# A change to a kernel

A Trainium2 kernel in raw Bass. Each change is traced through the code before it is run; then its result is given, and at the end why.

## The inputs

From the reference program:

~~~python
kernel_name = 'mk_seq_postln_d2_jaxref_r4_8a5948'
~~~

The reference program's inputs, by name, type and shape:

~~~text
L0_attn_x: float32 [4, 1024, 256]
L0_attn_Wq: float32 [256, 256]
L0_attn_Wk: float32 [256, 256]
L0_attn_Wv: float32 [256, 512]
L0_attn_Wg: float32 [256, 512]
L0_attn_Wgk1: float32 [256, 16]
L0_attn_Wgk2: float32 [16, 256]
L0_attn_bgk2: float32 [256]
L0_attn_Wo: float32 [512, 256]
L0_attn_rms_w: float32 [128]
L0_ffn_ln_gamma: float32 [256]
L0_ffn_ln_beta: float32 [256]
L0_ffn_router_w: float32 [8, 256]
L0_ffn_gate_up_w: float32 [8, 1536, 256]
L0_ffn_down_w: float32 [8, 256, 768]
L0_ffn_shared_gate_up_w: float32 [512, 256]
L0_ffn_shared_down_w: float32 [256, 256]
L1_attn_Wq: float32 [512, 256]
L1_attn_bq: float32 [512]
L1_attn_Wk: float32 [512, 256]
L1_attn_bk: float32 [512]
L1_attn_Wv: float32 [256, 256]
L1_attn_bv: float32 [256]
L1_attn_Wo: float32 [256, 256]
L1_attn_bo: float32 [256]
L1_attn_head_norm_w: float32 [16, 16]
L1_attn_lq1: float32 [16, 16]
L1_attn_lk1: float32 [16, 16]
L1_attn_lq2: float32 [16, 16]
L1_attn_lk2: float32 [16, 16]
L1_ffn_Wr: float32 [256, 8]
L1_ffn_Wi: float32 [8, 256, 256]
L1_ffn_Wo: float32 [8, 256, 256]
~~~

## The kernel

This version passes the check below. Parts that the changes do not touch are left out, as marked.

~~~python
from collections import namedtuple
from contextlib import ExitStack
import numpy as np
import concourse.bass as bass
from concourse import mybir
F32 = mybir.dt.float32
BF16 = mybir.dt.bfloat16
F32R = mybir.dt.float32r
I32 = mybir.dt.int32
U32 = mybir.dt.uint32
NT = 71
ALU = mybir.AluOpType
ACT = mybir.ActivationFunctionType
AX = mybir.AxisListType.X
HALF = (0, 1)
# ... lines 16 to 18 left out
        self.sem, self.n = sem, 0
    def on(self, ins):
        ins.then_inc(self.sem, 1)
        self.n += 1
        return self.n
# ... lines 24 to 34 left out
def mm3(e, o, lh, ll, rh, rl, start, stop):
    e.matmul(o, lh, rh, start=start, stop=False)
    e.matmul(o, lh, rl, start=False, stop=False)
    return e.matmul(o, ll, rh, start=False, stop=stop)
# ... lines 39 to 43 left out
        first = n if i == 0 else first
# ... lines 45 to 51 left out
    return e.activation(dst, tmp, ACT.Exp, scale=-0.5)
def layernorm_apply(e, K, tiles, outs):
    return [e.tensor_scalar(o, t, K.MV[:, i, 0:1], K.RS[:, i:i + 1], ALU.subtract, ALU.mult)
# ... lines 55 to 60 stand in the diff
    S = GLA(K.banks[0])
    sb = lambda n, s, d=F32: ctx.enter_context(nc.sbuf_tensor(n, s, d))
# ... lines 63 to 72 left out
    GAM, BET, RW = sb("GAM", [128, 256]), sb("BET", [128, 256]), sb("RW", [128, 2, 8])
# ... lines 74 to 78 left out
    GA, GE, GG = sb("GA", [128, 1024]), sb("GE", [128, 1024]), sb("GG", [128, 1024])
# ... lines 80 to 84 left out
    AT = sb("AT", [128, 16, 128])
    SG = sb("SG", [128, 4, 512])
# ... lines 87 to 92 stand in the diff
    xt_ld, xs_ld, xs_st = (S.g_xt0, S.g_xt1), (S.g_xs0, S.g_xs1), (S.g_st0, S.g_st1)
    nth = lambda t: 16 * (t // 2 + 1)
    ctx.close()
    turned = [list(range(8))]
    for t in range(8):
        turned.append([turned[-1][r] for r in (2, 5, 6, 3, 4, 1, 7, 0)])
    def sp(e):
# ... lines 100 to 105 left out
        for d, n in ((TRI, "c_tri"), (MSK, "c_msk"), (RMS, "rms"), (WO, "wo0")):
            e.dma_start(d[:], A[n]).then_inc(S.g_ld_tri, 16)
        e.dma_start(XTS[1][:].rearrange("p k b s -> p (k b) s"), A["xt"][1]).then_inc(S.g_xt1, 16)
        for t in HALF:
# ... lines 110 to 120 stand in the diff
                e.dma_start(x_out[:, :, u, :], XS[u % 2][:]).then_inc(xs_st[u % 2], 16)
# ... lines 122 to 127 left out
    def pool(e):
        for d, z in ((XG, 1.0), (QG, 0.0), (KZ, 0.0), (AT, 0.0), (ST8, 0.0)):
            e.memset(d[:], z).then_inc(S.g_cleared, 1)
        for t in range(9):
# ... lines 132 to 146 left out
            if t > 0:
# ... lines 148 to 151 left out
                e.wait_ge(own.pool.sem, n)
                e.tensor_tensor(nav[:, :, u, :], nav[:, :, u, :], BET[:].unsqueeze(1).to_broadcast([128, 4, 256]), ALU.add).then_inc(S.nr, 1)
# ... lines 154 to 159 stand in the diff
            if t == 0:
                e.wait_ge(S.g_xt0, 16)
                e.activation(XTH[:], XTS[0][:], ACT.Copy).then_inc(S.xhi, 1)
# ... lines 163 to 198 left out
            if t < 8:
                for h in HALF:
# ... lines 201 to 205 left out
                    e.activation(EP[:, h, :], PS[:, kb, :], ACT.Exp).then_inc(S.ep, 1)
# ... lines 207 to 212 stand in the diff
                        e.wait_ge(S.pe_kz, 2 * t + p + 1)
# ... lines 214 to 223 left out
            if t < 8:
# ... lines 225 to 230 left out
                if t < 7:
                    e.wait_ge(xt_ld[(t + 1) % 2], nth(t + 1))
                    e.wait_ge(S.pe_g, 4 * t + 4)
                    e.activation(XTH[:], XTS[(t + 1) % 2][:], ACT.Copy).then_inc(S.xhi, 1)
            if t > 0:
# ... lines 236 to 241 stand in the diff
                        if t > 0:
                            e.wait_ge(S.yy, 4 * t)
                        if b + hd:
                            e.wait_ge(own.act.sem, n)
                        n = own.act.on(e.activation(SQ[:], PS[:, bank[(3, 4, 7, 0)[b]], 128 * hd:128 * hd + 128], ACT.Square, accum_out=SS[:, 4 * b + hd:4 * b + hd + 1]))
# ... lines 247 to 253 stand in the diff
            xu = [XS[u % 2][:, b, :] for b in QUAD]
# ... lines 255 to 294 left out
            if t < 8:
                for h in HALF:
                    for p in HALF:
                        i = 2 * h + p
                        dst = AT[:].rearrange("p (b g) s -> p b g s", b=4)[:, 2 * p:2 * p + 2, 2 * h:2 * h + 2, :]
# ... lines 300 to 305 left out
                        for j in HALF:
# ... lines 307 to 312 stand in the diff
                    n = own.dve.on(a)
                e.wait_ge(own.dve.sem, n)
# ... lines 315 to 327 left out
            if t < 8:
                for c in HALF:
                    if c == 1 and t > 0:
                        turn_out()
                    for h in HALF:
                        for b in QUAD:
# ... lines 334 to 338 left out
                            else:
# ... lines 340 to 345 stand in the diff
                        e.wait_ge(S.sr, t + 1)
# ... lines 347 to 526 left out
    def done(e):
        e.wait_ge(S.lg, 8)
        e.wait_ge(S.nr, 8)
# ... lines 530 to 535 stand in the diff
        self.e, self.step, self.n = e, step, 0
    def wait(self):
        if self.n:
            self.e.wait_ge(self.step.sem, self.n)
    def put(self, ins):
        self.n = self.step.on(ins)
        return self.n
    def tt(self, o, x, y, op):
        self.wait()
        return self.put(self.e.tensor_tensor(o, x, y, op))
# ... lines 546 to 566 left out
    v.put(v.e.scalar_tensor_tensor(out=C.PB[:], in0=C.OH[:], scalar=-2.0, in1=C.PB[:], op0=ALU.mult, op1=ALU.add))
    top(C.M2, C.LG, C.R1)
def choice(sb, tag):
    t = [sb(n + tag, [128, 32, 8]) for n in ("LG", "PB", "OH", "T8")] + [sb(n + tag, [128, 32]) for n in ("M1", "M2", "R1")]
# ... lines 571 to 577 stand in the diff
    sb = lambda n, s, d=F32: ctx.enter_context(nc.sbuf_tensor(n, s, d))
    NALL = K.NALL
# ... lines 580 to 594 stand in the diff
    C = choice(sb, "a")
    t8 = lambda m: m.rearrange("p (t e) -> p t e", e=8)
# ... lines 597 to 603 stand in the diff
# ... lines 604 to 612 left out
    def sp(e):
        leave(e, K, before)
        for d, n in ((SLT, "c_slt"), (CNT, "c_cnt")):
# ... lines 616 to 623 stand in the diff
        residual(1)
        expert(0)
        expert(1)
# ... lines 627 to 635 stand in the diff
                e.wait_ge(xr_st[t % 2], nth(t))
                residual(t + 2)
            for x in {0: (2,), 1: (3, 4), 4: (5,), 5: (6,)}.get(t, ()):
                if x == 5:
                    e.wait_ge(S.pe_idx, 1)
# ... lines 641 to 647 stand in the diff
    def pool(e):
        leave(e, K, before)
        e.memset(ONE[:], 1.0).then_inc(S.m_one, 1)
# ... lines 651 to 658 left out
    def act(e):
        leave(e, K, before)
        def turned(t):
            for k in HALF:
                e.wait_ge(S.pe_snt, 2 * t + k + 1)
                if t > 0:
                    e.wait_ge(S.pe_sup, 4 * t)
                e.activation(SNT[:, k, :], PS[:, k, :], ACT.Copy).then_inc(S.snt, 1)
        def hidden(t):
            for n, f in enumerate((1, 0)):
                e.wait_ge(S.pe_sup, 4 * t + 2 * n + 1)
                if 2 * t + n:
                    e.wait_ge(S.shs, 2 * t + n)
                e.activation(SU, PS[:, 2 + 2 * f, :], ACT.Silu).then_inc(S.ssu, 1)
# ... lines 673 to 677 left out
        e.wait_ge(S.lgs, 1)
# ... lines 679 to 684 stand in the diff
        for t in range(1, 7):
            turned(t + 1)
# ... lines 687 to 692 stand in the diff
                e.wait_ge(S.pe_ht, s)
# ... lines 694 to 705 stand in the diff
        def hidden(t):
            for n, f in enumerate((1, 0)):
                e.wait_ge(S.pe_sup, 4 * t + 2 * n + 2)
                e.wait_ge(S.ssu, 2 * t + n + 1)
                if t > 0:
                    e.wait_ge(S.pe_sdn, 2 * t)
                e.tensor_tensor(SHS[:, f, :], PS[:, 3 + 2 * f, :], SU, ALU.mult).then_inc(S.shs, 1)
        def added(t):
            for p in HALF:
                e.wait_ge(S.pe_sdn, 2 * t + p + 1)
                e.wait_ge(xr_ld[t % 2], nth(t))
                e.tensor_tensor(XR[t % 2][:, 2 * p:2 * p + 2, :], XR[t % 2][:, 2 * p:2 * p + 2, :],
                                PS[:, 2 + p, :].rearrange("p (b d) -> p b d", b=2), ALU.add).then_inc(S.sxa, 1)
        v.red(C.M1[:], K.LGA[:], ALU.max)
        v.wait()
        e.tensor_tensor(C.LG[:], K.LGA[:], UP8(C.M1[:]), ALU.subtract).then_inc(S.lgs, 1)
        e.wait_ge(S.probs, 1)
        choose_after(v, K, C)
# ... lines 724 to 729 stand in the diff
# ... lines 730 to 747 left out
        v.put(e.scalar_tensor_tensor(out=POS, in0=BT[:].unsqueeze(1).to_broadcast([128, 32, 8]), scalar=128.0, in1=POS, op0=ALU.mult, op1=ALU.add))
# ... lines 749 to 768 left out
        def index():
# ... lines 770 to 773 left out
            e.wait_ge(S.half, 2)
            e.tensor_copy(IDX[:], IDH[:]).then_inc(S.idx, 1)
        def experts():
# ... lines 777 to 785 stand in the diff
            v.wait()
            v.put(e.reciprocal(GT[0][:], GT[1][:]))
# ... lines 788 to 802 left out
        added(4)
        experts()
# ... lines 805 to 820 stand in the diff
                if s > 0:
# ... lines 822 to 830 stand in the diff
                    e.wait_ge(y_st[(s - 1) % 2], nth(s - 3))
                e.tensor_copy(YI[(s - 1) % 2][:], PS[:, 3 * ((s - 1) % 2) + 2, 0:256]).then_inc(S.yo, 1)
    def pe(e):
# ... lines 834 to 839 stand in the diff
                    e.wait_ge(S.snt, 2 * t - 1 + k)
# ... lines 841 to 865 left out
        def number_rows():
            e.wait_ge(S.hots, 2)
            for i in range(64):
                k, t = i // 32, i % 32
# ... lines 870 to 875 stand in the diff
        e.wait_ge(S.chosen, 1)
# ... lines 877 to 890 left out
        def turn_rows(s):
            e.wait_ge(K.gathered[(s + 2) % 3], 16 * (s // 3 + 1))
            if s > 1:
                e.wait_ge(S.xit, s - 1)
            for k in HALF:
                a = e.transpose(PS[:, 6 + s % 2, 128 * k:128 * k + 128], XI[(s + 2) % 3][:, 128 * k:128 * k + 128], idn[:])
            a.then_inc(S.pe_xt, 1)
# ... lines 898 to 914 stand in the diff
                for i in range(6):
                    a = e.transpose(PS[:, b1 + i // 4, 128 * (i % 4):128 * (i % 4) + 128], HI[:, 128 * i:128 * i + 128], idn[:])
                a.then_inc(S.pe_ht, 1)
# ... lines 918 to 926 stand in the diff
                e.wait_ge(S.ht, s)
# ... lines 928 to 941 left out
F16 = mybir.dt.float16
# ... lines 943 to 954 left out
def rope(nc, A, K, PS, D, own, before):
    ctx = ExitStack()
    S = ROPE(K.banks[0])
    sb = lambda n, s, d=F32: ctx.enter_context(nc.sbuf_tensor(n, s, d))
    X, GT, PI = K.X, K.GT, K.PI
# ... lines 960 to 973 left out
    MW, MB, RW, BD, CQ = (sb(n, [128, 2]) for n in ("MW", "MB", "RTW", "BD", "CQ"))
# ... lines 975 to 982 left out
    place = lambda i: (i // 8, i // 2 % 2, i % 2, i // 4 % 2)
# ... lines 984 to 1054 left out
        def high(i):
            e.wait_ge(S.r_sum, 2 * i + 2)
            if i >= NP:
                e.wait_ge(pp_st[i % NP], 16 * (i // NP))
            e.activation(PP[i % NP][:, 0, :, :], TT[i % NP][:, 0:2, :], ACT.Copy).then_inc(S.r_hi, 1)
# ... lines 1060 to 1121 left out
        def low(i):
            e.wait_ge(S.r_hi, i + 1)
            e.tensor_tensor(PP[i % NP][:, 1, :, :], TT[i % NP][:, 0:2, :], PP[i % NP][:, 0, :, :], ALU.subtract).then_inc(S.r_lo, 1)
# ... lines 1125 to 1243 left out
    return namedtuple("Stage", "pe dve act pool sp done")(pe, dve, act, pool, sp, done)
# ... lines 1245 to 1251 stand in the diff
    S = ATT(K.banks[1])
    s4 = lambda n, s, d=F32: keep.enter_context(nc.sbuf_tensor(n, s, d))
    sb = lambda n, s, d=F32: ctx.enter_context(nc.sbuf_tensor(n, s, d))
    X = K.X
    NE = 4
# ... lines 1257 to 1262 left out
    OT = s4("OT", [128, 1024])
    OA = [s4(f"OA{i}", [128, 8, 256]) for i in range(2)]
    OB = s4("OB", [128, 8, 256])
# ... lines 1266 to 1268 left out
    MS, ML = s4("MS", [128, 128]), s4("ML", [128, 128])
    QS = [sb(f"QS{i}", [128, 2, 1024], F16) for i in range(4)]
    KS = [sb(f"KS{i}", [128, 2, 1024], F16) for i in range(4)]
    VP = [sb(f"VP{i}", [128, 8, 288]) for i in range(2)]
    E = sb("E", [128, NE, 4, 512])
# ... lines 1274 to 1278 left out
    qk_ld = (S.a_qk0, S.a_qk1, S.a_qk2, S.a_qk3)
# ... lines 1280 to 1292 stand in the diff
    order = []
    def turn(key, sem, value):
        n = len(order)
        turns[key] = (2 * (n % 2), order[n - 2] if n > 1 else None)
        order.append((sem, value))
    for w in range(-2, 32):
        for s in range(24):
            if w + 2 < 32 and s in unit_of:
# ... lines 1301 to 1307 stand in the diff
                if s == 9:
# ... lines 1309 to 1320 left out
    pairs_free = order[-2:]
    pv = lambda k: PS[:, k:k + 2, :]
    flat2 = lambda k: pv(k).rearrange("p k s -> p (k s)")
    singles = (4, 5, 6)
    def span(m):
        p, kt = blocks[m % 12]
        q0 = max(128 * kt, 512 * p)
# ... lines 1328 to 1370 left out
    def pool(e):
# ... lines 1372 to 1409 left out
        for w in range(32):
            for s in range(24):
                m = 12 * w + s // 2
                p, kt, q0, n = span(m)
# ... lines 1414 to 1420 stand in the diff
                    add_heads(w - 1)
# ... lines 1422 to 1444 left out
    def act(e):
# ... lines 1446 to 1454 left out
        def put_rows(v):
# ... lines 1456 to 1462 left out
            e.activation(MT[:], PS[0:32, kb, 0:128], ACT.Copy, scale=-1.0 / MAXUNIT).then_inc(S.mhi, 1)
        for w in range(-2, 32):
            for s in range(24):
# ... lines 1466 to 1487 stand in the diff
                if w >= 8 and w % 8 == 0 and s == 23:
# ... lines 1489 to 1495 left out
            if w < 0:
# ... lines 1497 to 1509 stand in the diff
        if v > 1:
# ... lines 1511 to 1523 left out
        kb, _ = turns["out", b, q]
# ... lines 1525 to 1622 left out
    def pe(e):
        before.done(e)
        def products(m, half):
            w = m // 12
            b, g = w // 8, w % 8
            p, kt, q0, n = span(m)
            if half == 0:
                if kt == 0:
                    if p == 1:
                        e.wait_ge(S.ot0, w + 1)
                    elif w > 0:
                        e.wait_ge(S.ot1, w)
# ... lines 1635 to 1644 stand in the diff
                a = e.matmul(PS[32 * jj:32 * jj + 32, 7, 512 - n + c0:512 - n + c1], VP[b % 2][:, kt, 17 * hd:17 * hd + 32],
                             E[:, m % NE, jj, c0:c1], start=kt == 0 and half == 0, stop=True, skip_group_check=True)
            if c1 == n:
                a.then_inc(S.pe_av, 1)
        def maximum(v, s):
            parts = units[unit_of[s]]
# ... lines 1651 to 1655 left out
# ... lines 1656 to 1662 stand in the diff
                    e.matmul(PS[:, kb + x, 0:n * len(parts)].rearrange("p (z s) -> p z s", s=n)[:, :, n - 128:n], IDB[:],
# ... lines 1664 to 1675 left out
        for w in range(-2, 32):
            for s in range(24):
                if w + 2 < 32 and s in unit_of:
                    maximum(w + 2, s)
# ... lines 1680 to 1701 stand in the diff
                    if s == 9:
                        pe_join(e, b)
                    if s in (12, 17):
# ... lines 1705 to 1716 stand in the diff
def mix(nc, A, K, PS, D, own, out, at, keep):
    S = MIX(K.banks[2])
    T = at.S
    X, OA, OB = K.X, at.OA, at.OB
    sb = lambda n, s, d=F32: keep.enter_context(nc.sbuf_tensor(n, s, d))
# ... lines 1722 to 1734 left out
    kinds = []
# ... lines 1736 to 1738 left out
    for i, (what, n, k) in enumerate(kinds):
        freed = (S.tx, 2 * n + k + 1) if what == "x" else (S.clo, n + 1)
        uses[what, n, k] = (4 + i % 3, i)
        kinds[i] = freed
# ... lines 1743 to 1749 stand in the diff
        for x in range(8):
            e.dma_start(WI[:, x], A["wi"][x]).then_inc(S.x_ld_w, 16)
# ... lines 1752 to 1758 left out
        def turned(n, k):
            bank, _ = uses["x", n, k]
            xf = XF[n % 2]
            c = slice(512 * n, 512 * n + 512)
            e.wait_ge(S.pe_tx, 2 * n + k + 1)
            if k == 0:
                if n > 1:
                    e.wait_ge(S.pe_lg2, n - 1)
                    e.wait_ge(S.zlo, n - 1)
                else:
                    e.wait_ge(T.pe_pj, 6)
            e.activation(xf[:, k, :], PS[:, bank, :], ACT.Copy).then_inc(S.tx, 1)
            if k == 1:
                e.wait_ge(S.tx, 2 * n + 2)
                e.activation(ZH[:, :, c], xf, ACT.Copy).then_inc(S.zhi, 1)
# ... lines 1774 to 1798 left out
        def turned(n):
            c = slice(512 * n, 512 * n + 512)
            e.wait_ge(S.zhi, n + 1)
            e.tensor_tensor(ZL[:, :, c], XF[n % 2], ZH[:, :, c].bitcast(F32), ALU.subtract).then_inc(S.zlo, 1)
# ... lines 1803 to 1869 left out
        def turned(n, k):
            bank, _ = uses["x", n, k]
            e.wait_ge(*free_of(("x", n, k)))
            e.wait_ge(T.xd, n + 1)
            for i in QUAD:
                a = e.transpose(PS[:, bank, 128 * i:128 * i + 128], X[:, 4 * n + i, 128 * k:128 * k + 128], idn[:])
            a.then_inc(S.pe_tx, 1)
# ... lines 1877 to 1925 left out
def program(nc, A, out):
    with ExitStack() as ctx:
        PS = ctx.enter_context(nc.psum_tensor("PS", [128, 8, 512], F32))
        sb = lambda n, s, d=F32, c=ctx: c.enter_context(nc.sbuf_tensor(n, s, d))
        small = dict(IDN=sb("IDN", [128, 128]), EPS=sb("EPS", [128, 4]), ST=sb("ST", [128, 4, 6]), MV=sb("MV", [128, 4, 2]),
                     LV=sb("LV", [128, 4]), RS=sb("RS", [128, 4]), IREV=sb("IREV", [128, 8]), SCL=sb("SCL", [128, 1]),
# ... lines 1932 to 1944 stand in the diff
        st_gla = gla(nc, A, K, PS, D, own)
        st_moe = moe(nc, A, K, PS, D, own, st_gla)
        first.close()
        K = K._replace(X=sb("X", [128, 32, 256]))
        st_rope = rope(nc, A, K, PS, D, own, st_moe)
        late = ExitStack()
        st_att, parts = attention(nc, A, K, PS, D, own, st_rope, late)
# ... lines 1952 to 1975 left out
def layout(inputs):
# ... lines 1977 to 1992 left out
# ... lines 1993 to 2006 stand in the diff
# ... lines 2007 to 2016 left out
    row = np.arange(128) // 2 % 8
# ... lines 2018 to 2040 left out
~~~

## The check

Each version is built for the chip and then run in the instruction-level simulator with its race detector on. The run must end, and the outputs must be finite and agree with the reference within bounds. A version can fail by a data race, a semaphore race, a deadlock, NaN or inf, wrong values, a read of memory that it has not written, or a refusal by the build. The simulator fills memory that was never written with NaN and refuses most reads of bytes that still belong to an earlier tile.

## Change 1, to the kernel above

~~~diff
--- before.py
+++ after.py
@@ -55,6 +55,7 @@
             for i, (t, o) in enumerate(zip(tiles, outs))]
 GLA = group("""g_ld_first g_ld_w g_ld_tri g_ld_out g_xt0 g_xt1 g_xs0 g_xs1 g_st0 g_st1 g_nst g_cleared
     pe_x1 pe_qk pe_g2 pe_v pe_yt pe_tri pe_wo pe_at pe_kz pe_g pe_ob pe_sk pe_o pe_nt pe_lg
+    g_ws g_wst wphi wplo
     xhi xlo whi wlo xg ga gg vv yt ep em qg kd kg at kz sga sg ss sr yy xa mv1 rs1 mv2 rs2 n2 nr ntt lg""")
 def gla(nc, A, K, PS, D, own):
     ctx = ExitStack()
@@ -87,6 +88,7 @@
     Y, YT = sb("Y", [128, 4, 512]), sb("YT", [128, 16, 128])
     ST8 = sb("S", [128, 2, 2, 4, 128])
     SQ = sb("SQ", [128, 128])
+    WIN, WPH, WPL = sb("WIN", [128, 1536]), sb("WPH", [128, 1536], F16), sb("WPL", [128, 1536], F16)
     SS, SL, SR = sb("SS", [128, 16]), sb("SL", [128, 16]), sb("SR", [128, 16])
     raw = {n: (Y if n in "qv" else YT)[:].rearrange("p a b -> p (a b)")[:, c:c + 2 * w].rearrange("p (k w) -> p k w", k=2)
            for n, c, w in (("q", 0, 256), ("k", 0, 256), ("v", 1024, 512), ("g", 1024, 512))}
@@ -110,11 +112,27 @@
             e.dma_start(XS[t][:], x_in[:, :, t, :]).then_inc(xs_ld[t], 16)
         for d, n in ((GAM, "gam"), (BET, "bet"), (RW, "rw")):
             e.dma_start(d[:], A[n]).then_inc(S.g_ld_out, 16)
+        def weights(c):
+            if c > 0:
+                e.wait_ge(S.wplo, c)
+            e.dma_start(WIN[:], A["we"][c // 2][:, 1536 * (c % 2):1536 * (c % 2) + 1536]).then_inc(S.g_ws, 16)
+        def pairs(c):
+            e.wait_ge(S.wplo, c + 1)
+            for d, o in ((WPH, 0), (WPL, 3072)):
+                e.dma_start(D.WP[c // 2][:, o + 1536 * (c % 2):o + 1536 * (c % 2) + 1536], d[:]).then_inc(S.g_wst, 16)
+        weights(0)
         for t in range(9):
+            if t > 0:
+                pairs(2 * t - 1)
+                if t < 8:
+                    weights(2 * t)
             if t < 6:
                 e.wait_ge(S.xlo, t + 1)
                 e.wait_ge(S.pe_x1, t + 1)
                 e.dma_start(XTS[t % 2][:].rearrange("p k b s -> p (k b) s"), A["xt"][t + 2]).then_inc(xt_ld[t % 2], 16)
+            if t < 8:
+                pairs(2 * t)
+                weights(2 * t + 1)
             if t > 0:
                 u = t - 1
                 e.wait_ge(S.mv2, u + 1)
@@ -154,6 +172,17 @@
     def act(e):
         def explog():
             e.preload_act_table_set("natural_log_exp_and_others")
+        def high(c):
+            e.wait_ge(S.g_ws, 16 * (c + 1))
+            if c > 0:
+                e.wait_ge(S.g_wst, 32 * c)
+            n = own.act.on(e.activation(WPH[:], WIN[:], ACT.Square, accum_out=K.WSS[:, c:c + 1]))
+            e.wait_ge(own.act.sem, n)
+            n = own.act.on(e.activation(K.WSC[:, c:c + 1], K.WSS[:, c:c + 1], ACT.Ln, bias=K.EPS[:, 3:4], scale=2.0 ** -30))
+            e.wait_ge(own.act.sem, n)
+            n = own.act.on(e.activation(K.WSC[:, c:c + 1], K.WSC[:, c:c + 1], ACT.Exp, scale=-0.5))
+            e.wait_ge(own.act.sem, n)
+            e.activation(WPH[:], WIN[:], ACT.Copy, scale=K.WSC[:, c:c + 1]).then_inc(S.wphi, 1)
         for t in range(9):
             u = t - 1
             bank = turned[t]
@@ -207,6 +236,7 @@
                     if t > 0:
                         e.wait_ge(S.kd, 2 * t)
                     e.activation(EM[:, h, :], PS[:, kb, :], ACT.Exp, scale=-1.0).then_inc(S.em, 1)
+                high(2 * t)
                 for p in HALF:
                     for c in HALF:
                         r = slice(64 * c, 64 * c + 64)
@@ -236,6 +266,12 @@
                 e.wait_ge(S.mv2, u + 1)
                 rsqrt(e, own.act, K, K.RS[:, 0:4], K.MV[:, 0:4, 1], K.LV[:, 0:4], 1.0, 0).then_inc(S.rs2, 1)
             if t < 8:
+                high(2 * t + 1)
+                if t == 0:
+                    e.wait_ge(S.g_ld_out, 48)
+                    for i, d in enumerate((GAM, BET)):
+                        n = own.act.on(e.activation(GE[:, 256 * i:256 * i + 256], d[:], ACT.Square, accum_out=K.GBN[:, i:i + 1]))
+                    e.wait_ge(own.act.sem, n)
                 for b in QUAD:
                     for hd in QUAD:
                         e.wait_ge(S.pe_o, 8 * t + 4 + b + 1)
@@ -247,7 +283,11 @@
                 e.wait_ge(own.act.sem, n)
                 rsqrt(e, own.act, K, SR[:], SS[:], SL[:], 1.0 / 128, 0).then_inc(S.sr, 1)
     def dve(e):
-        ln_free = [0]
+        def low(c):
+            e.wait_ge(S.wphi, c + 1)
+            if c > 0:
+                e.wait_ge(S.g_wst, 32 * c)
+            e.scalar_tensor_tensor(out=WPL[:], in0=WIN[:], scalar=K.WSC[:, c:c + 1], in1=WPH[:], op0=ALU.mult, op1=ALU.subtract).then_inc(S.wplo, 1)
         for t in range(9):
             u = t - 1
             bank = turned[t]
@@ -307,6 +347,8 @@
                             a = e.copy_predicated(dst[:, j], MSK[:].unsqueeze(1).to_broadcast([128, 2, 128]),
                                                   PS[:, bank[1 + i], 256 * j:256 * j + 256].rearrange("p (h s) -> p h s", h=2))
                         a.then_inc(S.at, 1)
+            if t < 8:
+                low(2 * t)
             if t > 0:
                 e.wait_ge(S.rs1, u + 1)
                 for a in layernorm_apply(e, K, xu, xu):
@@ -340,6 +382,7 @@
                                 e.wait_ge(S.g_cleared, 5)
                             e.scalar_tensor_tensor(out=ST8[:, 1 - c, h, b, :], in0=ST8[:, c, h, b, :], scalar=ecol,
                                                    in1=PS[:, bank[5 + h], 128 * b:128 * b + 128], op0=ALU.mult, op1=ALU.add).then_inc(S.ss, 1)
+                low(2 * t + 1)
                 for b in QUAD:
                     for hd in QUAD:
                         c = slice(128 * hd, 128 * hd + 128)
@@ -530,6 +573,7 @@
         e.wait_ge(S.g_st0, 64)
         e.wait_ge(S.g_st1, 64)
         e.wait_ge(S.g_nst, 128)
+        e.wait_ge(S.g_wst, 512)
     return namedtuple("Stage", "pe dve act pool sp done")(pe, dve, act, pool, sp, done)
 class Vector:
     def __init__(self, e, step):
@@ -571,7 +615,7 @@
     return namedtuple("Choice", "LG PB OH T8 M1 M2 R1")(*t)
 MOE = group("""m_ld_cnt m_ld_shared m_ld_we m_xr0 m_xr1 m_st0 m_st1 m_one m_y0 m_y1
     pe_snt pe_sup pe_sdn pe_cnt pe_xt pe_up0 pe_up pe_ht pe_dn
-    snt ssu shs sxa lgs probs chosen gap gexp pos place te row hot wgt hots pe_idx half idx xit si hh ht yo""")
+    snt ssu shs sxa lgs probs chosen gap gexp pos place te row hot pe_ss qs qr un gsc xsc xih wgt hots pe_idx half idx xit si hh ht yo""")
 def moe(nc, A, K, PS, D, own, before):
     ctx = ExitStack()
     S = MOE(K.banks[1])
@@ -580,15 +624,18 @@
     nav = NALL[:].rearrange("p (b t) d -> p b t d", b=4)
     x_out = D.XR.rearrange("p (b t) d -> p b t d", b=4)
     WALL = sb("WALL", [128, 8 * 4608])
-    SLT, ONE, CNT = sb("SLT", [128, 128]), sb("ONE", [128, 128]), sb("CNT", [128, 233])
+    SLT, ONE, CNT = sb("SLT", [128, 128]), sb("ONE", [128, 128]), sb("CNT", [128, 241])
     INC = sb("INC", [128, 32, 8])
     TL, IT, BT = (sb(n, [128, 8]) for n in ("TL", "IT", "BT_"))
-    TE, TI = sb("TE", [128, 72]), sb("TI", [128, 72], I32)
+    TE, TI = sb("TE", [128, 72]), sb("TI", [128, 144], I32)
+    TEF = sb("TEF", [128, 144])
     PF, TF, RF = sb("PF", [128, 2, 32]), sb("TF", [128, 2, 32]), sb("RF", [128, 2, 32])
     IDH, IDX = sb("IDH", [128, 72]), sb("IDX", [128, 72], U32)
     XB = sb("XB", [128, 3, 256])
     XI = [XB[:, i, :] for i in range(3)]
-    XIT = [sb(f"XIT{i}", [128, 2, 128]) for i in range(2)]
+    XIH, XIL = [[sb(f"XI{n}{i}", [128, 2, 128], F16) for i in range(2)] for n in "HL"]
+    QNS, UN, GSC = sb("QNS", [128, 3]), sb("UN", [128, 1]), sb("GSC", [128, 1])
+    XSC, POSR = sb("XSC", [128, 2, 72]), sb("POSR", [128, 256])
     SI, HB = sb("SI", [128, 768]), sb("HB", [128, 1536])
     HI, HT = HB[:, 0:768], HB[:, 768:1536].rearrange("p (i s) -> p i s", s=128)
     YI = [sb(f"YI{i}", [128, 256]) for i in range(2)]
@@ -597,7 +644,9 @@
     CC, TOT = t8(SI[:, 0:256]), t8(SI[:, 256:512])
     C32 = SI[:, 512:768].rearrange("p (e t) -> p e t", t=32)
     CT = t8(SI[:, 0:576])
-    POS = t8(XIT[0][:].rearrange("p k s -> p (k s)"))
+    POS = t8(POSR[:])
+    ISC = POSR[:, 0:16]
+    W16 = WALL[:].bitcast(F16)
     at = lambda c, n, k: WALL[:, 7 * 4608 + c:7 * 4608 + c + n].rearrange("p (k n) -> p k n", k=k)
     SGU, SNT, SDN, SHS, XR0 = at(0, 1024, 2), at(1024, 1024, 2), at(2048, 512, 2), at(2560, 1024, 2), at(3584, 1024, 4)
     spare = [WALL[:, 4608 * x:4608 * x + 4608].bitcast(BF16) for x in (5, 6)]
@@ -616,8 +665,13 @@
             e.dma_start(d[:], A[n]).then_inc(S.m_ld_cnt, 16)
         for d, n in ((SGU, "sgu"), (SDN, "sdn")):
             e.dma_start(d, A[n]).then_inc(S.m_ld_shared, 16)
-        def expert(x, c0=0, c1=4608):
+        def pairs(x, c0=0, c1=6144):
+            e.dma_start(W16[:, 9216 * x + c0:9216 * x + c1], D.WP[x][:, c0:c1]).then_inc(S.m_ld_we, 16)
+        def second(x, c0=3072, c1=4608):
             e.dma_start(WALL[:, 4608 * x + c0:4608 * x + c1], A["we"][x][:, c0:c1]).then_inc(S.m_ld_we, 16)
+        def expert(x):
+            pairs(x)
+            second(x)
         def residual(t):
             e.dma_start(XR[t % 2], x_out[:, :, t, :]).then_inc(xr_ld[t % 2], 16)
         residual(0)
@@ -627,9 +681,10 @@
         for t in range(8):
             if t == 7:
                 e.wait_ge(S.m_st0, nth(6))
-                expert(7, 3584, 4608)
+                second(7, 3584, 4608)
                 e.wait_ge(S.pe_sdn, 16)
-                expert(7, 2048, 3584)
+                pairs(7, 4096, 6144)
+                second(7, 3072, 3584)
             e.wait_ge(S.sxa, 2 * t + 2)
             e.dma_start(x_out[:, :, t, :], XR[t % 2]).then_inc(xr_st[t % 2], 16)
             if t < 6:
@@ -641,7 +696,7 @@
                 expert(x)
             if t == 6:
                 e.wait_ge(S.pe_sup, 32)
-                expert(7, 0, 2048)
+                pairs(7, 0, 4096)
         for s in range(NT):
             e.wait_ge(S.yo, s + 1)
             e.dma_start(D.YS[128 * s:128 * s + 128, :], YI[s % 2][:]).then_inc(y_st[s % 2], 16)
@@ -679,6 +734,10 @@
         e.activation(C.PB[:], C.LG[:], ACT.Exp).then_inc(S.probs, 1)
         e.wait_ge(S.gap, 1)
         e.activation(C.R1[:], C.R1[:], ACT.Exp).then_inc(S.gexp, 1)
+        e.wait_ge(S.qs, 2)
+        n = own.act.on(e.activation(QNS[:], QNS[:], ACT.Ln, bias=K.EPS[:, 3:4]))
+        e.wait_ge(own.act.sem, n)
+        e.activation(QNS[:], QNS[:], ACT.Exp, scale=0.5).then_inc(S.qr, 1)
         hidden(0)
         turned(1)
         hidden(1)
@@ -687,6 +746,15 @@
             if t < 3:
                 weigh(t - 1)
             hidden(t + 1)
+        def high(s):
+            e.wait_ge(S.pe_xt, s + 1)
+            e.wait_ge(S.xsc, 2)
+            if s > 1:
+                e.wait_ge(S.pe_up, s - 1)
+            for k in HALF:
+                a = e.activation(XIH[s % 2][:, k, :], PS[:, 6 + s % 2, 128 * k:128 * k + 128], ACT.Copy, scale=XSC[:, k, s:s + 1])
+            a.then_inc(S.xih, 1)
+        high(0)
         for s in range(NT + 1):
             if s > 0:
                 b0 = 3 * ((s - 1) % 2)
@@ -694,12 +762,14 @@
                 if s > 1:
                     e.wait_ge(S.pe_dn, s - 1)
                 e.activation(HB[:, 768:1536], PS[:, b0:b0 + 2, :].rearrange("p k s -> p (k s)")[:, 0:768], ACT.Copy).then_inc(S.ht, 1)
+            if s + 1 < NT:
+                high(s + 1)
             if s < NT:
                 gu = PS[:, 3 * (s % 2):3 * (s % 2) + 3, :].rearrange("p k s -> p (k s)")
                 e.wait_ge(S.pe_up, s + 1)
                 if s > 0:
                     e.wait_ge(S.hh, s)
-                e.activation(SI[:], gu[:, 0:768], ACT.Silu).then_inc(S.si, 1)
+                e.activation(SI[:], gu[:, 0:768], ACT.Silu, scale=UN[:, 0:1]).then_inc(S.si, 1)
     def dve(e):
         leave(e, K, before)
         v = Vector(e, own.dve)
@@ -724,6 +794,10 @@
         v.wait()
         e.tensor_tensor(C.R1[:], C.M2[:], C.M1[:], ALU.subtract).then_inc(S.gap, 1)
         e.tensor_tensor(CC, C.OH[:], C.LG[:], ALU.add).then_inc(S.chosen, 1)
+        e.wait_ge(S.pe_ss, 1)
+        e.tensor_copy(QNS[:, 0:2], K.GBN[:]).then_inc(S.qs, 1)
+        e.wait_ge(S.qs, 1)
+        e.tensor_reduce(QNS[:, 2:3], PS[:, 7, 0:16], AX, ALU.add).then_inc(S.qs, 1)
         hidden(0)
         added(0)
         pre = PS[:, 6, 0:256].rearrange("p (t e) -> p t e", e=8)
@@ -777,9 +851,30 @@
             v.tt(CT, IT[:].unsqueeze(1).to_broadcast([128, 72, 8]), CNT[:, 32:104].unsqueeze(2).to_broadcast([128, 72, 8]), ALU.is_le)
             v.red(TE[:], CT, ALU.add)
             v.wait()
-            v.put(e.tensor_scalar(TE[:], TE[:], 7.0, 4608.0, ALU.min, ALU.mult))
+            v.put(e.tensor_scalar(TE[:], TE[:], 7.0, None, ALU.min))
             v.wait()
-            e.tensor_copy(TI[:], TE[:]).then_inc(S.te, 1)
+            v.put(e.tensor_scalar(TEF[:, 0:72], TE[:], 4608.0, None, ALU.mult))
+            v.put(e.tensor_scalar(TEF[:, 72:144], TE[:], 9216.0, None, ALU.mult))
+            v.wait()
+            e.tensor_copy(TI[:], TEF[:]).then_inc(S.te, 1)
+        def scales():
+            e.wait_ge(S.qr, 1)
+            n = own.dve.on(e.scalar_tensor_tensor(out=UN[:], in0=QNS[:, 0:1], scalar=16.0, in1=QNS[:, 1:2], op0=ALU.mult, op1=ALU.add))
+            v.n = n
+            v.wait()
+            e.scalar_tensor_tensor(out=UN[:], in0=UN[:], scalar=2.0 ** -30, in1=QNS[:, 2:3], op0=ALU.mult, op1=ALU.mult).then_inc(S.un, 1)
+            e.wait_ge(S.un, 1)
+            e.reciprocal(GSC[:], UN[:]).then_inc(S.gsc, 1)
+            v.put(e.reciprocal(ISC, K.WSC[:]))
+            e.wait_ge(S.gsc, 1)
+            v.wait()
+            v.put(e.tensor_scalar(ISC, ISC, GSC[:, 0:1], None, ALU.mult))
+            for k in HALF:
+                v.tt(CT, TE[:].unsqueeze(2).to_broadcast([128, 72, 8]), CNT[:, 233:241].unsqueeze(1).to_broadcast([128, 72, 8]), ALU.is_equal)
+                v.tt(CT, CT, ISC.rearrange("p (x k) -> p k x", k=2)[:, k].unsqueeze(1).to_broadcast([128, 72, 8]), ALU.mult)
+                v.wait()
+                e.tensor_reduce(XSC[:, k, :], CT, AX, ALU.add).then_inc(S.xsc, 1)
+                e.wait_ge(S.xsc, k + 1)
         def gates():
             e.wait_ge(S.gexp, 1)
             v.put(e.tensor_scalar(GT[1][:], C.R1[:], 1.0, None, ALU.add))
@@ -805,16 +900,23 @@
         hidden(5)
         gates()
         added(5)
-        for t in (6, 7):
-            hidden(t)
-            added(t)
+        hidden(6)
+        scales()
+        added(6)
+        hidden(7)
+        added(7)
         def turned(s):
-            e.wait_ge(S.pe_xt, s + 1)
+            e.wait_ge(S.xih, s + 1)
             if s > 1:
                 e.wait_ge(S.pe_up, s - 1)
-            e.tensor_copy(XIT[s % 2][:], PS[:, 6 + s % 2, 0:256].rearrange("p (k s) -> p k s", k=2)).then_inc(S.xit, 1)
+            for k in HALF:
+                a = e.scalar_tensor_tensor(out=XIL[s % 2][:, k, :], in0=PS[:, 6 + s % 2, 128 * k:128 * k + 128], scalar=XSC[:, k, s:s + 1],
+                                           in1=XIH[s % 2][:, k, :], op0=ALU.mult, op1=ALU.subtract)
+            a.then_inc(S.xit, 1)
         turned(0)
         for s in range(NT + 1):
+            if s + 1 < NT:
+                turned(s + 1)
             if s < NT:
                 gu = PS[:, 3 * (s % 2):3 * (s % 2) + 3, :].rearrange("p k s -> p (k s)")
                 e.wait_ge(S.si, s + 1)
@@ -822,9 +924,7 @@
                     e.wait_ge(S.pe_ht, s)
                 else:
                     e.wait_ge(S.m_st1, nth(7))
-                e.tensor_tensor(HI, gu[:, 768:1536], SI[:], ALU.mult).then_inc(S.hh, 1)
-            if s + 1 < NT:
-                turned(s + 1)
+                e.scalar_tensor_tensor(out=HI, in0=gu[:, 768:1536], scalar=UN[:, 0:1], in1=SI[:], op0=ALU.mult, op1=ALU.mult).then_inc(S.hh, 1)
             if s > 0:
                 e.wait_ge(S.pe_dn, s)
                 if s > 2:
@@ -834,6 +934,12 @@
         leave(e, K, before)
         idn = K.IDN
         wide = lambda r, off, n: WALL[:, bass.ds(r + off, n)]
+        high = lambda r, off, n: W16[:, bass.ds(r + off, n)]
+        def up_rows(o, s, r, c):
+            e.wait_ge(S.xit, s + 1)
+            for k in HALF:
+                a = mm3(e, o, XIH[s % 2][:, k, :], XIL[s % 2][:, k, :], high(r, 1536 * k + 512 * c, 512), high(r, 3072 + 1536 * k + 512 * c, 512), k == 0, k == 1)
+            return a
         def turn(t):
             for k in HALF:
                 if t > 0:
@@ -870,6 +976,8 @@
                 e.wait_ge(S.hot, 2 * k + 2)
                 a = e.matmul(PS[:, 7, 0:144].rearrange("p (q s) -> p q s", q=2), ROW[k][:, t, :], TIL[k][:, :, t, :], start=i == 0, stop=i == 63)
             a.then_inc(S.pe_idx, 1)
+        e.wait_ge(S.m_one, 1)
+        e.matmul(PS[:, 7, 0:16], ONE[:], K.WSS[:], start=True, stop=True).then_inc(S.pe_ss, 1)
         turn(0)
         up(0)
         turn(1)
@@ -898,17 +1006,16 @@
         turn_rows(0)
         e.wait_ge(S.sxa, 16)
         e.wait_ge(S.te, 1)
-        e.wait_ge(S.m_ld_we, 160)
+        e.wait_ge(S.m_ld_we, 288)
         for s in range(NT + 1):
             b0, b1 = 3 * (s % 2), 3 * ((s - 1) % 2)
             if s < NT:
                 r = e.value_load(TI[0:1, s:s + 1], min_val=0, max_val=7 * 4608)
-                e.wait_ge(S.xit, s + 1)
+                r16 = e.value_load(TI[0:1, 72 + s:73 + s], min_val=0, max_val=7 * 9216)
                 if s > 1:
                     e.wait_ge(S.ht, s - 1)
                 for c in HALF:
-                    for k in HALF:
-                        a = e.matmul(PS[:, b0 + c, :], XIT[s % 2][:, k, :], wide(r, 1536 * k + 512 * c, 512), start=k == 0, stop=k == 1)
+                    a = up_rows(PS[:, b0 + c, :], s, r16, c)
                 a.then_inc(S.pe_up0, 1)
             if s > 0:
                 e.wait_ge(S.hh, s)
@@ -918,9 +1025,7 @@
             if s < NT:
                 if s > 1:
                     e.wait_ge(S.yo, s - 1)
-                for k in HALF:
-                    a = e.matmul(PS[:, b0 + 2, :], XIT[s % 2][:, k, :], wide(r, 1536 * k + 1024, 512), start=k == 0, stop=k == 1)
-                a.then_inc(S.pe_up, 1)
+                up_rows(PS[:, b0 + 2, :], s, r16, 2).then_inc(S.pe_up, 1)
             if s + 1 < NT:
                 turn_rows(s + 1)
             if s > 0:
@@ -1245,7 +1350,6 @@
 ATT = group("""a_ld_m a_ld_w a_ld_lq a_qk0 a_qk1 a_qk2 a_qk3 a_row0 a_row1 a_row2 a_row3 a_vp0 a_vp1
     pe_mx mx mxc pe_nm mhi mlow pe_sc ex sel pe_av ot0 ot1 pe_hd ohs rcp nlr hd oa sq1 sq2 ms rt osc1 osc2 pe_pj pj pe_op op mv4 rs4 xd
     ones_k lam1 lam2 lamx nlam hnw bo idb mr""")
-LAG = 2
 MAXUNIT = 2.0 ** 15
 def attention(nc, A, K, PS, D, own, before, keep):
     ctx = ExitStack()
@@ -1280,13 +1384,22 @@
     row_ld = (S.a_row0, S.a_row1, S.a_row2, S.a_row3)
     vp_ld = (S.a_vp0, S.a_vp1)
     last = lambda i, y: (i, y, 128 * (i // 4 * 4), 128 * (i % 4 + 1))
-    units = [[(i, y, 0, 512)] for i in range(4, 8) for y in HALF]
-    units += [[last(i, y)] for i in (2, 3, 6, 7) for y in HALF]
-    units += [[last(i, y) for y in HALF] for i in (1, 5)] + [[last(i, y) for y in HALF for i in (0, 4)]]
-    slots = [2 * n + s for n in range(12) for s in HALF if 2 * n + s not in (3, 7, 11, 15, 21)]
-    unit_of = dict(zip(slots, range(19)))
+    left = [[(i, y, 0, 512)] for i in range(4, 8) for y in HALF]
+    right = [[last(i, y)] for i in (3, 7) for y in HALF]
+    shorter = [[last(i, y)] for i in (2, 6) for y in HALF]
+    short = [[last(i, y) for y in HALF] for i in (1, 5)] + [[last(i, y) for y in HALF for i in (0, 4)]]
+    placed = dict(zip((5, 9, 13, 15, 16, 19, 21, 22), left)) | dict(zip((0, 2, 8, 10), right))
+    placed |= dict(zip((1, 6, 14, 18), shorter)) | dict(zip((11, 12, 3), short))
+    units = [placed[s] for s in sorted(placed)]
+    unit_of = {s: u for u, s in enumerate(sorted(placed))}
+    weighted = {5: (0, 0), 6: (0, 1), 7: (1, 0), 8: (1, 1), 9: (2, 0), 10: (3, 0)} | {13 + k: (4 + k // 2, k % 2) for k in range(10)}
+    weighted |= {23: (9, 0), 24: (9, 1), 25: (10, 0), 26: (11, 0)}
     NU = len(units)
     blocks = [(p, kt) for p in HALF for kt in range(4 * p + 4)]
+    heads_two = [128 * min(4 * p + 4 - kt, 4) <= 256 for p, kt in blocks]
+    exps = [2 if two else 4 for two in heads_two]
+    first_exp = [sum(exps[:j]) for j in range(13)]
+    exps_to = lambda m: first_exp[12] * (m // 12) + first_exp[m % 12]
     def tail(w):
         return (w - 9) // 8 if w >= 9 and w % 8 == 1 else None
     turns = {}
@@ -1301,7 +1414,7 @@
                 turn(("max", w + 2, s), S.mx, NU * (w + 2) + unit_of[s] + 1)
             if w >= 1 and s == 4 and w + 1 < 32:
                 turn(("rows", w + 1), S.mhi, 2 * w + 4)
-            if w >= 1 and s == 6:
+            if w >= 1 and s == 5:
                 turn(("heads", w - 1), S.ohs, w)
             if tail(w) is not None:
                 b = tail(w)
@@ -1414,7 +1527,7 @@
                 if w >= 1 and s == 5 and w + 1 < 32:
                     low_rows(w + 1)
                 if s % 2 and q0 == 128 * kt:
-                    e.wait_ge(S.ex, 4 * m + 4)
+                    e.wait_ge(S.ex, exps_to(m + 1))
                     e.affine_select(out=E[:, m % NE, :, 0:128], in_=E[:, m % NE, :, 0:128], pattern=[[0, 4], [1, 128]],
                                     compare_op=ALU.is_ge, fill=0.0, base=0, channel_multiplier=-1).then_inc(S.sel, 1)
                 if w >= 1 and s == 12:
@@ -1466,22 +1579,24 @@
                 if w >= 0:
                     m = 12 * w + s // 2
                     p, kt, q0, n = span(m)
-                    for x in HALF:
-                        i = 48 * w + 2 * s + x
+                    two = heads_two[m % 12]
+                    for x in HALF if not two or s % 2 == 0 else ():
+                        i = exps_to(m) + (x if two else 2 * (s % 2) + x)
                         e.wait_ge(S.pe_sc, i + 1)
                         if m >= NE:
                             e.wait_ge(S.pe_av, m - NE + 1)
                         elif i == 0:
                             e.wait_ge(S.mr, 1)
-                        e.activation(E[:, m % NE, 2 * (s % 2) + x, 0:n], PS[:, singles[i % 3], 0:n], ACT.Exp, scale=K.SCL[:]).then_inc(S.ex, 1)
+                        if two:
+                            dst, src = E[:, m % NE, x:4:2, 0:n], PS[:, singles[i % 3], 0:2 * n].rearrange("p (y s) -> p y s", y=2)
+                        else:
+                            dst, src = E[:, m % NE, 2 * (s % 2) + x, 0:n], PS[:, singles[i % 3], 0:n]
+                        e.activation(dst, src, ACT.Exp, scale=K.SCL[:]).then_inc(S.ex, 1)
                     if s == 11:
-                        e.wait_ge(S.pe_av, 12 * w + 4)
-                        if w > 0:
-                            e.wait_ge(S.pe_hd, w)
-                        e.activation(OT[:, 0:512], PS[:, 7, :], ACT.Copy).then_inc(S.ot0, 1)
+                        out_of(e, w, 0)
                 if w >= 1 and s == 3:
-                    second_half(e, w - 1)
-                if w >= 1 and s == 7:
+                    out_of(e, w - 1, 1)
+                if w >= 1 and s == 6:
                     take_heads(e, w - 1)
                 if w >= 1 and s == 4 and w + 1 < 32:
                     put_rows(w + 1)
@@ -1497,13 +1612,13 @@
                 put_rows(w + 2)
             if w == -2:
                 lambdas()
-        second_half(e, 31)
+        out_of(e, 31, 1)
         take_heads(e, 31)
-    def second_half(e, w):
-        e.wait_ge(S.pe_av, 12 * w + 12)
+    def out_of(e, w, p):
+        e.wait_ge(S.pe_av, 12 * w + 8 * p + 4)
         if w > 0:
             e.wait_ge(S.pe_hd, w)
-        e.activation(OT[:, 512:1024], PS[:, 7, :], ACT.Copy).then_inc(S.ot1, 1)
+        e.activation(OT[:, 512 * p:512 * p + 512], PS[:, 7, :], ACT.Copy).then_inc((S.ot0, S.ot1)[p], 1)
     def take_heads(e, v):
         kb, _ = turns["heads", v]
         e.wait_ge(S.pe_hd, v + 1)
@@ -1635,10 +1750,8 @@
                 if q0 == 128 * kt:
                     e.wait_ge(S.sel, 8 * w + kt + 1)
                 else:
-                    e.wait_ge(S.ex, 4 * m + 4)
+                    e.wait_ge(S.ex, exps_to(m + 1))
                 e.wait_ge(vp_ld[b % 2], 16 * (b // 2 + 1))
-            elif n <= 256:
-                return
             c0, c1 = (256 * half, min(n, 256 * half + 256))
             for jj in QUAD:
                 hd = 2 * g + jj // 2
@@ -1656,7 +1769,7 @@
             i, y, c0, n = parts[0]
             masked = c0 + n == 128 * (i + 1)
             if masked:
-                if v == 0 and unit_of[s] < 9:
+                if v == 0:
                     e.wait_ge(S.idb, 1)
                     e.wait_ge(S.mr, 1)
                 for x in HALF:
@@ -1680,22 +1793,28 @@
                 if w >= 0:
                     m = 12 * w + s // 2
                     p, kt, q0, n = span(m)
-                    y = s % 2
-                    for x in HALF:
-                        i = 48 * w + 2 * s + x
-                        r = slice(64 * x, 64 * x + 50)
-                        if i > 2:
-                            e.wait_ge(S.ex, i - 2)
-                        e.wait_ge(row_ld[w % 4], 64 * (w // 4 + 1))
-                        if i == 0:
-                            e.wait_ge(S.ones_k, 128)
-                        e.matmul(PS[:, singles[i % 3], 0:n], KS[w % 4][r, y, 128 * kt:128 * kt + 128], QS[w % 4][r, y, q0:q0 + n],
-                                 start=True, stop=True).then_inc(S.pe_sc, 1)
-                if w >= 0 and m >= LAG:
-                    products(m - LAG, s % 2)
+                    two = heads_two[m % 12]
+                    for y in (HALF if s % 2 == 0 else ()) if two else (s % 2,):
+                        for x in HALF:
+                            i = exps_to(m) + (x if two else 2 * y + x)
+                            r = slice(64 * x, 64 * x + 50)
+                            if i > 2:
+                                e.wait_ge(S.ex, i - 2)
+                            e.wait_ge(row_ld[w % 4], 64 * (w // 4 + 1))
+                            if i == 0:
+                                e.wait_ge(S.ones_k, 128)
+                            c = n * y if two else 0
+                            a = e.matmul(PS[:, singles[i % 3], c:c + n], KS[w % 4][r, y, 128 * kt:128 * kt + 128], QS[w % 4][r, y, q0:q0 + n],
+                                         start=True, stop=True)
+                            if y == 1 or not two:
+                                a.then_inc(S.pe_sc, 1)
+                if w >= 0 and s in weighted:
+                    products(12 * w + weighted[s][0], weighted[s][1])
+                if w >= 1 and s + 24 in weighted:
+                    products(12 * w - 12 + weighted[s + 24][0], weighted[s + 24][1])
                 if w >= 1 and s == 4 and w + 1 < 32:
                     put_rows(w + 1)
-                if w >= 1 and s == 6:
+                if w >= 1 and s == 5:
                     pe_heads(e, w - 1)
                 if tail(w) is not None:
                     b = tail(w)
@@ -1705,12 +1824,11 @@
                         pe_out(e, b, s // 17)
             if w < 0:
                 put_rows(w + 2)
-        for m in range(384 - LAG, 384):
-            products(m, 0)
-            products(m, 1)
+        for s in (24, 25, 26):
+            products(372 + weighted[s][0], weighted[s][1])
         pe_heads(e, 31)
     stage = namedtuple("Stage", "pe dve act pool sp")(pe, dve, act, pool, sp)
-    parts = dict(S=S, OA=OA, OB=OB, MS=MS, turns=turns, pairs_free=pairs_free, roots=roots, join_out=join_out, root4=root4, means=means, out_add=out_add,
+    parts = dict(S=S, OA=OA, OB=OB, MS=MS, turns=turns, pairs_free=pairs_free, exps=exps_to(384), roots=roots, join_out=join_out, root4=root4, means=means, out_add=out_add,
                  norm_x=norm_x, pe_heads=pe_heads, pe_join=pe_join, pe_out=pe_out)
     return stage, namedtuple("Parts", parts)(**parts)
 MIX = group("""x_ld_w x_ld_r x_st0 x_st1 pe_tx tx zhi zlo pe_jn chi clo pe_lg2 lgs2 probs2 wts1 wts2 comb pe_y yadd mv5 rs5 yn""")
@@ -1743,7 +1861,7 @@
     last_free = kinds[-3:]
     def free_of(key):
         bank, i = uses[key]
-        return kinds[i - 3] if i > 2 else (T.ex, 32 * 48 - 2 + i)
+        return kinds[i - 3] if i > 2 else (T.ex, at.exps - (at.exps - 1 - i) % 3)
     def sp(e):
         e.wait_ge(T.pe_av, 384)
         e.dma_start(RW2[:], A["wr2"]).then_inc(S.x_ld_r, 16)
@@ -1932,13 +2050,14 @@
                      GT=[sb(f"GT{i}", [128, 32]) for i in range(2)], PI=[sb(f"PI{i}", [128, 32], U32) for i in range(2)])
         first = ExitStack()
         small.update(NALL=sb("NALL", [128, 32, 256], F32, first), LGA=sb("LGA", [128, 32, 8], F32, first), X=None,
-                     banks=[[ctx.enter_context(nc.semaphore(f"s{i}_{j}")) for j in range(n)] for i, n in enumerate((57, 53, 22))],
+                     WSS=sb("WSS", [128, 16], F32, first), WSC=sb("WSC", [128, 16], F32, first), GBN=sb("GBN", [128, 2], F32, first),
+                     banks=[[ctx.enter_context(nc.semaphore(f"s{i}_{j}")) for j in range(n)] for i, n in enumerate((61, 53, 22))],
                      left=ctx.enter_context(nc.semaphore("left")), cleared=ctx.enter_context(nc.semaphore("cleared")),
                      gathered=[ctx.enter_context(nc.semaphore(f"gathered{i}")) for i in range(3)], fetched=[ctx.enter_context(nc.semaphore(f"fetched{i}")) for i in range(2 * AHEAD + 2)])
         K = namedtuple("Kept", small)(**small)
         dram = lambda n, s, d=F32: nc.dram_tensor(n, s, d, kind="Internal").ap()
         D = dict(XN=dram("x_normed", (4096, 256)), YS=dram("ys_sorted", (128 * NT, 256)), XR=dram("x_resid", (128, 32, 256)),
-                 PARTS=dram("parts", (2, 4, 2, 4, 128, 1024), F16), VP=dram("values", (4, 128, 8, 288)))
+                 PARTS=dram("parts", (2, 4, 2, 4, 128, 1024), F16), VP=dram("values", (4, 128, 8, 288)), WP=dram("pairs_of_weights", (8, 128, 6144), F16))
         D = namedtuple("Dram", D)(**D)
         own = {n: Step(ctx.enter_context(nc.semaphore(f"own_{n}"))) for n in ("dve", "act", "pool")}
         own = namedtuple("Own", own)(**own)
@@ -1993,14 +2112,14 @@
     a["c_tri"] = up.astype(np.float32) / 16
     a["c_msk"] = up.astype(np.int32)
     a["c_idn"] = np.eye(128, dtype=np.float32)
-    a["c_eps"] = np.tile(np.array([1e-5, 1e-6, 1.0, 0.0], np.float32), (128, 1))
+    a["c_eps"] = np.tile(np.array([1e-5, 1e-6, 1.0, 1e-28], np.float32), (128, 1))
     a["c_irev"] = np.tile(np.arange(8, 0, -1).astype(np.float32), (128, 1))
     tk = lambda w: kc(np.ascontiguousarray(w.T))
     a["rw"] = tk(f("L0_ffn_router_w"))
     a["we"] = np.stack([np.concatenate([tk(g).reshape(128, -1), tk(d).reshape(128, -1)], 1)
                         for g, d in zip(f("L0_ffn_gate_up_w"), f("L0_ffn_down_w"))])
     a["c_slt"] = (i[:, None] < i[None, :]).astype(np.float32)
-    a["c_cnt"] = np.concatenate([np.tile(np.concatenate([128.0 * np.arange(32), np.arange(72), np.arange(128)]), (128, 1)), i[:, None]], 1).astype(np.float32)
+    a["c_cnt"] = np.concatenate([np.tile(np.concatenate([128.0 * np.arange(32), np.arange(72), np.arange(128)]), (128, 1)), i[:, None], np.tile(np.arange(8), (128, 1))], 1).astype(np.float32)
     a["sgu"], a["sdn"] = tk(f("L0_ffn_shared_gate_up_w")), tk(f("L0_ffn_shared_down_w"))
     order = np.array([32 * (2 * g + y) + 16 * c + 8 * h + d
                       for c in range(2) for h in range(2) for g in range(8) for d in range(8) for y in range(2)])
~~~

### Trace

1. Hunks in order.
- GLA: semaphores `g_ws g_wst wphi wplo`; tiles WIN (fp32), WPH, WPL (F16); `weights` DMAs into WIN and `pairs` DMAs into D.WP; ACT `high`, DVE `low`; GBN sums through GE; `done` waits `g_wst` 512.
- MOE: eight new semaphore names; CNT 241 columns, TI 144, TEF, XIH/XIL, QNS, UN, GSC, XSC, POSR, W16; `expert` split into two DMAs; `scales`; ACT `high(s)`; DVE `turned` moved earlier; PE `up_rows`, a matmul into PS bank 7, `m_ld_we` 288.
- ATT: new `placed`, `weighted`, `exps_to`; heads slot 6 to 5; `out_of`; two heads per score bank; early return in `products` removed.
- MIX: `free_of`. Program: WSS, WSC, GBN, bank sizes (61, 53, 22), D.WP, constants.

2. Semaphore names. GLA lists 12+15+4+30 = 61, matching 61. MOE lists 10+9+28 = 47, within 53.

3. Space in GLA. WIN, WPH and WPL add 6144+3072+3072 = 12288 bytes per partition. Most of lines 63 to 84 are left out, so no total can be formed. MOE growth is about 2.5 KiB beside WALL's 147456 bytes.

4. Weight chain. `weights(c)` waits `wplo` c, so `low(c-1)` has read WIN. `low` waited `wphi` c, so ACT has read it too. `high(c)` waits `g_ws` 16(c+1), with one load in flight, and `g_wst` 32c. `pairs(c)` waits `wplo` c+1, which needs `high(c)`, which needs 32c, so later stores cannot fill that count. Sixteen pairs give 512. No data race here.

5. Can SP block its own inputs? At t=1 SP runs `pairs(1)`, `weights(2)`, the XTS load, then `pairs(2)`. That waits on `low(2)`, which stands in DVE's t=1 before the `rs1` wait. The load of XS for u+2 follows later in SP's t=1 and is used by DVE at t=3. `xt[3]` is issued before `pairs(2)`. `high(2)` needs only `pairs(1)` and `weights(2)`. The printed lines form no cycle.

6. GE as scratch at t=0. ACT writes `GE[:, 0:512]` after `g_ld_out` 48 and waits on its own semaphore. The other users of GE are left out.

7. MOE weight layout. W16 holds 9216 F16 per expert; columns 0:6144 cover fp32 columns 0:3072, and `second` fills 3072:4608.
- Expert 7: `pairs(7, 0, 4096)` covers fp32 0:2048 (SGU, SNT) after `pe_sup` 32.
- `pairs(7, 4096, 6144)` and `second(7, 3072, 3584)` cover 2048:3584 after `pe_sdn` 16.
- Count: 7×2+4 = 18 DMAs, 288. The old count was 7+3 = 10, 160. Both agree.
- Read bound: 7×9216+3072+1536+1024+512 = 70656, below 73728.

8. Bank 7 and scales. The `pe_ss` matmul follows `m_one`; DVE reduces it after `pe_ss` 1. `number_rows` waits `hots`, whose increments are left out. `qs` goes 1, 2 in order; `qr` precedes `scales`. The XIH scale is GSC/WSC, the weight is W·WSC, the product carries GSC = 1/UN, and Silu and HI multiply by UN. `ISC` column 2x+k matches chunk c. The arithmetic closes.

9. Bank 6+s%2 in the expert loop. ACT `high(s)` reads, DVE waits `xih` s+1 and then reads, PE rewrites after `xit` s-1. Moved `turned(s+1)` needs `high(s+1)`, which needs `turn_rows(s+1)` at the end of PE's trip s-... correction: PE trip s issues `turn_rows(s+1)` after waiting `hh` s and `yo` s-1. Both come from DVE trip s-1, so no cycle arises.

10. Attention counts. `blocks` gives n = 512, 384, 256, 128 for p=0, and five of 512, then 384, 256, 128 for p=1. `exps` = 4,4,2,2,4,4,4,4,4,4,2,2, total 40; `first_exp` = 0,4,8,10,12,…,36,38,40. `placed` has 19 distinct slots. `weighted` gives each block one `pe_av` increment, and blocks 2, 3, 10, 11 get half 0 only, which replaces the removed return. `free_of` with 1280 exps: i=0,1,2 give 1279, 1280, 1278; index 1278 has residue 0, matching bank 4.

11. Two-head score banks, PE waits. Block 2, s=4, i=8 (x=0) and 9 (x=1), banks `singles[2]`=6 and `singles[0]`=4. Order is (y0,x0), (y0,x1), (y1,x0), (y1,x1). `ex` i-2 = 6 frees index 5's read of bank 6; `ex` 7 frees index 6's read of bank 4. The increments fall on y=1: `pe_sc` 9, then 10, matching `wait_ge(S.pe_sc, i + 1)`. Each bank takes only one x, so one row tile (`r` at 0 or 64). Across blocks a bank changes row tile only after the `ex` wait. The Trainium skill, "PSUM — Partial Sum Buffer", says `first_mm` clears bits and not data, so y=1's start leaves y=0's columns readable. The same page says matmuls complete in program order, so `pe_sc` covers y=0. `x:4:2` maps y to slot 2y+x as before.

12. E ring and cycles. ACT at block m waits `pe_av` m-3, that is `products(m-4)`. Block 4 (s=8) needs block 0, finished at s=6. Block 8 (s=16) needs block 4, finished at s=14. Next window's block 0 needs block 8, finished at s=22; block 1 (s=2) needs block 9, at s=24, that is s=0; blocks 2 and 3 need s=25, 26. PE at s=4 waits `ex` 7, block 1's third exp, already free. At s=12 PE needs only `ex`.

13. Bank 7 and OT. `out_of(e, w, 0)` at ACT s=11 waits `pe_av` 12w+4, issued at PE s=10. PE s=13 waits `ot0` w+1. `out_of(e, w-1, 1)` at ACT s=3 waits 12w, issued at PE s=2 after `sel` for block 11. PE s=5 waits `ot1` w. `pe_heads` at s=5 follows, and `out_of` waits `pe_hd`. In `turns`, s=5 holds max then heads, the same order as PE. `take_heads` at ACT s=6 frees the pair for the turn two later. Turn order near there: rows (4), max (5), heads (5), max (6), max (8). Max (8) waits `ohs`, given at ACT s=6 after exps of block 3, issued after max (6), which waits max (5)'s reader on DVE. No cycle appears.

14. Mask waits. With v=0 every masked unit now waits `idb` and `mr`; slot 0 is masked, so this is covered. The `n <= 256` units keep n·len(parts) ≤ 512.

15. Weighing. No fault is certain on the printed lines. The open risks are SBUF space after the 12 KiB in step 3, GE and bank 7 users that are left out, and F16 range. WPH first takes squares of raw weights, and the scaled weights are bounded by 2^15 because their sum of squares is 2^30. The riskiest new access is the shared score bank of step 11, closed by `e.wait_ge(S.ex, i - 2)` and the increment under `if y == 1 or not two`. The forecast is a pass.

Verdict before the run: it passes the check (chance of passing: 62 in 100).

### Result

The version passed the check. It also gave the right result on a Trainium2 chip.

## Why change 1 passed

A near version read memory that it had not written, or went out of bounds:

~~~text
RuntimeError: Attempt to read data for sbuf tensor GBN (id: 22) accessed memory that's partially uninitialized
~~~

From that version to this one (the hunks that bear on the fault; 7 others are left out):

~~~diff
--- before.py
+++ after.py
@@ -635,5 +635,5 @@
     XI = [XB[:, i, :] for i in range(3)]
     XIH, XIL = [[sb(f"XI{n}{i}", [128, 2, 128], F16) for i in range(2)] for n in "HL"]
-    QNS, UN, GSC = sb("QNS", [128, 4]), sb("UN", [128, 1]), sb("GSC", [128, 1])
+    QNS, UN, GSC = sb("QNS", [128, 3]), sb("UN", [128, 1]), sb("GSC", [128, 1])
     XSC, POSR = sb("XSC", [128, 2, 72]), sb("POSR", [128, 256])
     SI, HB = sb("SI", [128, 768]), sb("HB", [128, 1536])
@@ -795,5 +796,5 @@
         e.tensor_tensor(CC, C.OH[:], C.LG[:], ALU.add).then_inc(S.chosen, 1)
         e.wait_ge(S.pe_ss, 1)
-        e.tensor_copy(QNS[:], K.GBN[:]).then_inc(S.qs, 1)
+        e.tensor_copy(QNS[:, 0:2], K.GBN[:]).then_inc(S.qs, 1)
         e.wait_ge(S.qs, 1)
         e.tensor_reduce(QNS[:, 2:3], PS[:, 7, 0:16], AX, ALU.add).then_inc(S.qs, 1)
@@ -2049,5 +2051,5 @@
         first = ExitStack()
         small.update(NALL=sb("NALL", [128, 32, 256], F32, first), LGA=sb("LGA", [128, 32, 8], F32, first), X=None,
-                     WSS=sb("WSS", [128, 16], F32, first), WSC=sb("WSC", [128, 16], F32, first), GBN=sb("GBN", [128, 4], F32, first),
+                     WSS=sb("WSS", [128, 16], F32, first), WSC=sb("WSC", [128, 16], F32, first), GBN=sb("GBN", [128, 2], F32, first),
                      banks=[[ctx.enter_context(nc.semaphore(f"s{i}_{j}")) for j in range(n)] for i, n in enumerate((61, 53, 22))],
                      left=ctx.enter_context(nc.semaphore("left")), cleared=ctx.enter_context(nc.semaphore("cleared")),
~~~

It holds because every new statistics tile is read only as wide as it is written. The rule comes from the checker: a version can fail by a read of memory that it has not written.

GBN has one printed writer, the ACT loop over `(GAM, BET)` with `accum_out=K.GBN[:, i:i + 1]`, which fills columns 0 and 1. It has one printed reader, `e.tensor_copy(QNS[:, 0:2], K.GBN[:])`, which takes the whole tile. `sb("GBN", [128, 2], F32, first)` makes the two widths equal. QNS closes the same way: the copy fills columns 0:2, the `tensor_reduce` fills `QNS[:, 2:3]`, and the Ln over `QNS[:]` of a `[128, 3]` tile waits for `S.qs` 2.

The near version declared GBN and QNS as `[128, 4]` and ran `e.tensor_copy(QNS[:], K.GBN[:])`. Columns 2 and 3 of GBN had no printed writer, which matches "GBN (id: 22) accessed memory that's partially uninitialized". The message does not name the instruction; the copy is GBN's only printed reader, and it takes all four columns.

On a chip that version is not run. The reduce overwrites column 2 and `scales` reads columns 0 to 2, so the stale column 3 would likely go unused. The version that passed also gave the right result on a chip.

The trace in hindsight. Steps 4, 7 and 9 to 13 carried the forecast, but no step compared GBN's writer with its reader; GBN appears only in step 1.

False steps:
- Step 1, "eight new semaphore names": MOE gains seven.
- Step 2, "10+9+28 = 47": it is 10+9+31 = 50, still within 53.
- Step 12, "At s=12 PE needs only `ex`": its score matmuls also wait on `row_ld`, and slot 12 holds a `maximum` unit.

Steps 3, 6 and 8 marked left-out lines. Step 5's timing of the XS load rested on left-out lines without saying so. The passing check settles SBUF space and the GE and bank 7 ordering; the chip result settles F16 range for these inputs.

To carry over. When a change adds a small tile filled column by column, as through `accum_out`, count the columns written and compare them with the declared width and with every `[:]` read of that tile and of the tile it is copied into.
